# A change to a kernel

A Trainium2 kernel in Tile for eight cores. Each change is traced through the code before it is run; then its result is given, and at the end why.

## The inputs

From the reference program:

~~~python
kernel_name = 'mk_conv_seq_d1_conv_nchw512_r2_6f6ea7'
_drawn_inputs = setup_float32
def setup_float32(seed: int=0):
    np.random.seed(seed)
    _w = jnp.asarray
    def _rec_inputs():
        import jax
        import jax.numpy as jnp
        _gk = jax.random.key(0)
        x = 7.22e-05 + 1 * jax.random.normal(jax.random.fold_in(_gk, 1), (4, 256, 32, 32), jnp.float32)
        return x
    x = _rec_inputs()
    def _L0_conv_setup():
        import jax, jax.numpy as jnp
        import numpy as np
        N_HEADS = 4
        N_GROUPS = 32
        EPS = 1e-05
        def _group_norm(x, w, b):
            bsz, c, h, wd = x.shape
            xg = x.reshape(bsz, N_GROUPS, c // N_GROUPS, h, wd)
            mean = xg.mean(axis=(2, 3, 4), keepdims=True)
            var = xg.var(axis=(2, 3, 4), keepdims=True)
            xg = (xg - mean) * jax.lax.rsqrt(var + EPS)
            x = xg.reshape(bsz, c, h, wd)
            return x * w[None, :, None, None] + b[None, :, None, None]
        def _conv1x1(x, w, b):
            return jnp.einsum('bchw,oc->bohw', x, w) + b[None, :, None, None]
        key = jax.random.key(0)
        ks = jax.random.split(key, 6)
        c = 256
        x = jax.random.normal(ks[0], (4, c, 32, 32), dtype=jnp.float32)
        s = 1.0 / np.sqrt(c)
        wq = jax.random.normal(ks[1], (c, c), dtype=jnp.float32) * s
        wk = jax.random.normal(ks[2], (c, c), dtype=jnp.float32) * s
        wv = jax.random.normal(ks[3], (c, c), dtype=jnp.float32) * s
        wp = jax.random.normal(ks[4], (c, c), dtype=jnp.float32) * s
        zeros = jnp.zeros((c,), dtype=jnp.float32)
        return {'x': x, 'gn_w': jnp.ones((c,), dtype=jnp.float32), 'gn_b': zeros, 'wq': wq, 'bq': zeros, 'wk': wk, 'bk': zeros, 'wv': wv, 'bv': zeros, 'wp': wp, 'bp': zeros}
    _L0_conv_all = _L0_conv_setup()
    _L0_conv_in = {k: v for k, v in _L0_conv_all.items() if k in ('gn_w', 'gn_b', 'wq', 'bq', 'wk', 'bk', 'wv', 'bv', 'wp', 'bp')}
    del _L0_conv_all
    return {'x': x, 'L0_conv_gn_w': _L0_conv_in['gn_w'], 'L0_conv_gn_b': _L0_conv_in['gn_b'], 'L0_conv_wq': _L0_conv_in['wq'], 'L0_conv_bq': _L0_conv_in['bq'], 'L0_conv_wk': _L0_conv_in['wk'], 'L0_conv_bk': _L0_conv_in['bk'], 'L0_conv_wv': _L0_conv_in['wv'], 'L0_conv_bv': _L0_conv_in['bv'], 'L0_conv_wp': _L0_conv_in['wp'], 'L0_conv_bp': _L0_conv_in['bp']}
def setup_float32(seed=0):
    import zlib
    import numpy as np
    out = dict(_drawn_inputs(seed))
    spreads = {'L0_conv_gn_w': (1.0, 0.2),
     'L0_conv_gn_b': (0.0, 0.1),
     'L0_conv_bq': (0.0, 0.8),
     'L0_conv_bk': (0.0, 0.8),
     'L0_conv_bv': (0.0, 0.1),
     'L0_conv_bp': (0.0, 0.1)}
    factors = {}
    for name, (base, spread) in spreads.items():
        noise = np.random.default_rng([zlib.crc32(name.encode()), seed]).standard_normal(out[name].shape)
        drawn = base * np.exp(spread * noise) if base else spread * noise
        out[name] = jnp.asarray(drawn.astype(out[name].dtype))
    for name, factor in factors.items():
        out[name] = (out[name] * factor).astype(out[name].dtype)
    return out
def setup_inputs():
    return {k: jnp.asarray(v).astype(jnp.bfloat16) for k, v in setup_float32(0).items()}
~~~

## The kernel

This version passes the check below.

~~~python
import concourse.bass as bass
import concourse.mybir as mybir
from concourse.libnrt import PhysicalAddress, get_dma_mask_from_physical, logical_to_physical_core_id
BF = mybir.dt.bfloat16
F32 = mybir.dt.float32
AF = mybir.ActivationFunctionType
ALU = mybir.AluOpType
ET = mybir.EngineType
C = 256
T = 1024
NB = 4
ORDER = [("p", 0), ("p", 1), ("p", 2), ("o", 0), ("p", 3), ("o", 1), ("o", 2), ("o", 3)]
EPS = 1e-5
def input_shard_spec():
    return {
        "x": (("core_a", "core_b"), None, None, None),
        "L0_conv_wq": ("hbm", None),
        "L0_conv_wk": ("hbm", None),
        "L0_conv_wv": ("hbm", None),
        "L0_conv_bq": ("hbm",),
        "L0_conv_bk": ("hbm",),
        "L0_conv_bv": ("hbm",),
    }
def kernel(tc, ins, outs):
    nc = tc.nc
    x = ins["x"][:, :, :, :].rearrange("b (ct p) h w -> (b ct) p (h w)", p=128)
    out_v = outs[0][:, :, :, :].rearrange("b (ct p) h w -> p (b ct) (h w)", p=128)
    from contextlib import ExitStack
    with ExitStack() as st:
        cp = st.enter_context(tc.tile_pool(name="cp", bufs=1))
        ep = st.enter_context(tc.tile_pool(name="ep", bufs=6))
        pp = st.enter_context(tc.tile_pool(name="pp", bufs=4))
        sp = st.enter_context(tc.tile_pool(name="spsum", bufs=3, space=bass.MemoryType.PSUM))
        mp = st.enter_context(tc.tile_pool(name="mpsum", bufs=2, space=bass.MemoryType.PSUM))
        pieces = [(i, 0, 2) for i in range(NB - 1)] + [(NB - 1, 0, 1), (NB - 1, 1, 2)]
        recv = [cp.tile([128, 4, c1 - c0, 256], BF, name=f"recv{i}_{c0}") for i, c0, c1 in pieces]
        arecv = [cp.tile([128, 2, 128], BF, name=f"arecv{k}") for k in range(2)]
        cc = st.enter_context(
            tc.collective(replica_groups=[list(range(8))], shared_outs=[a[:] for a in arecv] + [r[:] for r in recv], sems=2 + len(pieces))
        )
        st.enter_context(tc.manual_schedule(engines={ET.PE, ET.Activation, ET.DVE}))
        mine = nc.tensor.partition_id() % 2
        theirs = 1 - mine
        xt = cp.tile([128, 2, T], BF, name="xt")
        vrow = cp.tile([6, 128], BF, name="vrow")
        vrow2 = cp.tile([3, 128], BF, name="vrow2")
        wn = {n: cp.tile([128, C], BF, name=n + "_n") for n in ("wq", "wk", "wv")}
        wpn = cp.tile([128, 2, C], BF, name="wp_n")
        def ld_x(eng, ct, hh):
            eng.dma_start(out=xt[:, ct, hh * 512 : hh * 512 + 512], in_=x[ct][:, hh * 512 : hh * 512 + 512])
        def ld_w(eng, n):
            eng.dma_start(out=wn[n][:], in_=ins["L0_conv_" + n][:, :])
        def ld_v(eng, n, r, k):
            eng.dma_start(out=vrow[r : r + k, :], in_=ins["L0_conv_" + n][:].rearrange("(k p) -> k p", p=128))
        def ld_v2(eng, n, r, k):
            eng.dma_start(out=vrow2[r : r + k, :], in_=ins["L0_conv_" + n][:].rearrange("(k p) -> k p", p=128))
        nc.scalar.preload_act_table(AF.Abs_reciprocal_sqrt)
        ld_x(nc.sync, 0, 0)
        ld_x(nc.scalar, 0, 1)
        ld_x(nc.sync, 1, 0)
        ld_x(nc.scalar, 1, 1)
        ld_w(nc.sync, "wk")
        ld_w(nc.sync, "wq")
        ld_w(nc.sync, "wv")
        ld_v(nc.sync, "bq", 4, 1)
        ld_v(nc.sync, "bk", 5, 1)
        nc.sync.dma_start(out=wpn[:], in_=ins["L0_conv_wp"][:, :].rearrange("(ot p) c -> p ot c", p=128))
        warm = cp.tile([128, 512], BF, name="warm")
        ident = cp.tile([128, 128], BF, name="ident")
        nc.vector.memset(ident[:], 1.0)
        gmat = cp.tile([128, 128], F32, name="gmat")
        nc.vector.memset(gmat[:], 0.125)
        nc.vector.memset(warm[:], 0.0)
        epsc = cp.tile([128, 1], F32, name="epsc")
        nc.vector.memset(epsc[:], EPS)
        nc.gpsimd.affine_select(out=ident[:], in_=ident[:], compare_op=ALU.is_equal, fill=0.0, base=0, pattern=[[-1, 128]], channel_multiplier=1)
        g3 = gmat[:].rearrange("p (g e) -> p g e", e=8)
        nc.gpsimd.affine_select(out=g3, in_=g3, compare_op=ALU.is_ge, fill=0.0, base=0, pattern=[[-8, 16], [0, 8]], channel_multiplier=1)
        nc.gpsimd.affine_select(out=g3, in_=g3, compare_op=ALU.is_ge, fill=0.0, base=7, pattern=[[8, 16], [0, 8]], channel_multiplier=-1)
        ld_v(nc.gpsimd, "gn_w", 0, 2)
        ld_v(nc.gpsimd, "gn_b", 2, 2)
        ld_v2(nc.gpsimd, "bv", 0, 1)
        ld_v2(nc.gpsimd, "bp", 1, 2)
        v_sb = cp.tile([128, 8, 2, 65], BF, name="v_sb")
        nc.gpsimd.memset(v_sb[:, :, :, 64:65], 1.0)
        wps = mp.tile([128, 512], F32, name="m")
        def spin(n, cols, off=0):
            for _ in range(n):
                nc.tensor.matmul(wps[:, 0:cols], lhsT=warm[:, 0:128], rhs=warm[:, 0:cols], start=True, stop=True)
        for off in (mine, theirs):
            nc.tensor.matmul(wps[:, 0:128], lhsT=warm[:, 0:128], rhs=warm[:, bass.ds(off * 128, 128)], start=True, stop=True)
        spin(5, 512)
        st6 = cp.tile([128, 3, 6], F32, name="st6")
        mv = cp.tile([128, 2], F32, name="mv")
        s2 = cp.tile([128, 2], F32, name="s2")
        sm = cp.tile([128, 2, 2], F32, name="sm")
        junk = cp.tile([128, 2, 512], BF, name="junk")
        nc.vector.bn_stats(out=st6[:, 0, :], in_=xt[:, 0, 0:512])
        nc.vector.bn_aggr(out=mv[:], in_=st6[:, 0, :])
        nc.scalar.activation(junk[:, 0, :], xt[:, 0, 512:1024], AF.Copy, scale=1.0 / 1024, accum_out=s2[:, 0:1])
        nc.scalar.activation(junk[:, 1, :], xt[:, 0, 512:1024], AF.Square, scale=1024.0**-0.5, accum_out=s2[:, 1:2])
        nc.vector.bn_stats(out=st6[:, 1, :], in_=xt[:, 1, 0:512])
        nc.vector.bn_stats(out=st6[:, 2, :], in_=xt[:, 1, 512:1024])
        half = cp.tile([128, 2], F32, name="half")
        nc.scalar.activation(half[:, 0:1], mv[:, 0:1], AF.Square, scale=0.5**0.5)
        nc.scalar.activation(half[:, 1:2], mv[:, 1:2], AF.Identity, scale=0.5, bias=half[:, 0:1])
        nc.scalar.activation(sm[:, 0, 0:1], mv[:, 0:1], AF.Identity, scale=0.5, bias=s2[:, 0:1])
        nc.scalar.activation(sm[:, 0, 1:2], half[:, 1:2], AF.Identity, bias=s2[:, 1:2])
        nc.vector.bn_aggr(out=sm[:, 1, :], in_=st6[:, 1:3, :].rearrange("p a b -> p (a b)"))
        nc.vector.scalar_tensor_tensor(out=sm[:, 1, 1:2], in0=sm[:, 1, 0:1], scalar=sm[:, 1, 0:1], in1=sm[:, 1, 1:2], op0=ALU.mult, op1=ALU.add)
        gps = mp.tile([128, 2, 2], F32, name="m")
        wT = sp.tile([128, 2, 3, 128], BF, name="s")
        for w, n in enumerate(("wk", "wq", "wv")):
            for ct in range(2):
                nc.tensor.transpose(wT[:, ct, w, :], wn[n][:, ct * 128 : ct * 128 + 128], ident[:])
        spin(1, 256)
        nc.tensor.matmul(gps[:].rearrange("p a b -> p (a b)"), lhsT=gmat[:], rhs=sm[:].rearrange("p a b -> p (a b)"), start=True, stop=True)
        vps = sp.tile([128, 6], BF, name="s")
        nc.tensor.transpose(vps[:], vrow[:], ident[0:6, 0:6])
        wr = cp.tile([128, 2, 3, 128], BF, name="wr")
        wt = cp.tile([128, 2, 3, 128], BF, name="wt")
        nvar = cp.tile([128, 2], F32, name="nvar")
        rstd = cp.tile([128, 2], F32, name="rstd")
        xn = [cp.tile([128, 2, 512], BF, name=f"xn{hh}") for hh in range(2)]
        vcol = cp.tile([128, 6], F32, name="vcol")
        vcol2 = cp.tile([128, 3], F32, name="vcol2")
        gbb = cp.tile([128, 2], BF, name="gbb")
        def centre(ct, hh):
            sl = slice(hh * 512, hh * 512 + 512)
            nc.vector.tensor_scalar(out=xn[hh][:, ct, :], in0=xt[:, ct, sl], scalar1=gps[:, ct, 0:1], scalar2=None, op0=ALU.subtract)
        for ct in range(2):
            nc.vector.tensor_scalar(out=nvar[:, ct : ct + 1], in0=gps[:, ct, 0:1], scalar1=gps[:, ct, 0:1], scalar2=gps[:, ct, 1:2], op0=ALU.mult, op1=ALU.subtract)
        nc.scalar.copy(wr[:], wT[:])
        nc.scalar.activation(rstd[:], nvar[:], AF.Abs_reciprocal_sqrt, scale=-1.0, bias=epsc[:])
        nc.scalar.copy(vcol[:], vps[:])
        nc.scalar.copy(gbb[:], vps[:, 2:4])
        nc.scalar.preload_act_table(AF.Exp)
        centre(0, 0)
        centre(1, 0)
        def scale_w(eng, ct, lo, hi):
            eng.tensor_scalar(out=wt[:, ct, lo:hi, :], in0=wr[:, ct, lo:hi, :], scalar1=rstd[:, ct : ct + 1], scalar2=vcol[:, ct : ct + 1], op0=ALU.mult, op1=ALU.mult)
        scale_w(nc.vector, 0, 0, 2)
        scale_w(nc.vector, 1, 0, 2)
        spin(20, 128)
        bps = mp.tile([128, 6], F32, name="m")
        for k, w in enumerate((1, 0, 2)):
            for ct in range(2):
                nc.tensor.matmul(bps[:, k : k + 1], lhsT=wr[:, ct, w, :], rhs=gbb[:, ct : ct + 1], start=(k == 0 and ct == 0), stop=(k == 2 and ct == 1), skip_group_check=True)
        bias = cp.tile([128, 3], F32, name="bias")
        nc.vector.tensor_tensor(out=bias[:, 0:2], in0=bps[:, 0:2], in1=vcol[:, 4:6], op=ALU.add)
        centre(0, 1)
        centre(1, 1)
        for ct in range(2):
            scale_w(nc.gpsimd, ct, 2, 3)
        k_sb = cp.tile([128, T], BF, name="k_sb")
        q_sb = cp.tile([128, 8, 128], BF, name="q_sb")
        def mm_k(ps, hh):
            for ct in range(2):
                nc.tensor.matmul(ps, lhsT=wt[:, ct, 0, :], rhs=xn[hh][:, ct, :], start=(ct == 0), stop=(ct == 1))
        def mm_q(ps, hh, which):
            for ct in range(2):
                xv = xn[hh][:, ct, :].rearrange("p (i r) -> p i r", r=256)
                nc.tensor.matmul(ps, lhsT=wt[:, ct, 1, :], rhs=xv[:, :, bass.ds(which * 128, 128)], start=(ct == 0), stop=(ct == 1))
        def ev_q(ps, b0, n):
            nc.vector.tensor_scalar(out=q_sb[:, b0 : b0 + n, :], in0=ps, scalar1=bias[:, 0:1], scalar2=None, op0=ALU.add)
        def mm_v(ps, hh, ts=range(4)):
            for t in ts:
                for ct in range(2):
                    nc.tensor.matmul(ps[:, t, :], lhsT=xn[hh][:, ct, t * 128 : t * 128 + 128], rhs=wt[:, ct, 2, :], start=(ct == 0), stop=(ct == 1))
        def ev_v(ps, t0):
            nc.vector.tensor_copy(v_sb[:, t0 : t0 + 4, :, 0:64], ps[:].rearrange("p t (h d) -> p t h d", d=64))
        s_t = {}
        e_t = {}
        av_t = {}
        def mm_s(n):
            b, g = n // 2, n % 2
            kind, i = ORDER[b]
            qb = i + NB * (kind == "o")
            s = s_t[n] = sp.tile([128, 2, 4, 128], F32, name="s")
            for t4 in range(4):
                t = 4 * g + t4
                for j in range(2):
                    nc.tensor.matmul(s[:, j, t4, :], lhsT=k_sb[64 * j : 64 * j + 64, t * 128 : t * 128 + 128], rhs=q_sb[64 * j : 64 * j + 64, qb, :], start=True, stop=True)
        def do_exp(n):
            e = e_t[n] = ep.tile([128, 2, 4, 128], BF, name="e")
            if n == 15:
                for lo, hi in ((0, 3), (3, 4)):
                    nc.scalar.activation(e[:, :, lo:hi], s_t[n][:, :, lo:hi], AF.Exp, scale=0.125)
            else:
                nc.scalar.activation(e[:], s_t[n][:], AF.Exp, scale=0.125)
        bank = {}
        def mm_av(n, k0=0, k1=4):
            b, g = n // 2, n % 2
            if b not in bank:
                bank[b] = mp.tile([128, 512], F32, name="m") if b < 7 else sp.tile([128, 512], F32, name="s")
            av = bank[b][:, 0:130].rearrange("p (j d) -> p j d", d=65)
            for t4 in range(k0, k1):
                for j in range(2):
                    nc.tensor.matmul(
                        av[:, j, :],
                        lhsT=e_t[n][:, j, t4, :],
                        rhs=v_sb[:, 4 * g + t4, j, :],
                        start=(g == 0 and t4 == 0 and j == 0),
                        stop=(g == 1 and t4 == 3 and j == 1),
                        skip_group_check=True,
                    )
        a_t = {}
        atp = cp.tile([128, NB, 128], BF, name="atp")
        ato = cp.tile([128, NB, 128], BF, name="ato")
        def norm(b):
            av = bank[b][:, 0:130].rearrange("p (j d) -> p j d", d=65)
            r = pp.tile([128, 2], F32, name="r")
            nc.vector.reciprocal(r[:], av[:, :, 64])
            a_t[b] = pp.tile([128, 2, 64], BF, name="a")
            nc.vector.tensor_tensor(out=a_t[b][:], in0=av[:, :, 0:64], in1=r[:].unsqueeze(2).to_broadcast([128, 2, 64]), op=ALU.mult)
        def transp(b):
            tps = bank[b][:, 128:256]
            nc.tensor.matmul(tps, lhsT=a_t[b][:].rearrange("p h d -> p (h d)"), rhs=ident[:], start=True, stop=True)
            kind, i = ORDER[b]
            dst = atp if kind == "p" else ato
            nc.vector.tensor_scalar(out=dst[:, i, :], in0=tps, scalar1=bias[:, 2:3], scalar2=None, op0=ALU.add)
        wpt = cp.tile([128, 2, 2, 128], BF, name="wpt")
        def wp_turn(b):
            ps = bank[b][:, 256:512].bitcast(BF).rearrange("p (a c) -> p a c", a=4)
            for k, off in enumerate((mine, theirs)):
                for ot in range(2):
                    nc.tensor.transpose(ps[:, 2 * k + ot, :], wpn[:, ot, bass.ds(off * 128, 128)], ident[:])
            return lambda: nc.vector.tensor_copy(wpt[:].rearrange("p a b c -> p (a b) c"), ps)
        def proj(i, b=None):
            if b is not None:
                ops = [bank[b][:, 256:384], bank[b][:, 384:512]]
            elif i == NB - 2:
                t = sp.tile([128, 512], F32, name="s")
                ops = [t[:, 0:128], t[:, 128:256]]
            else:
                ops = [mp.tile([128, 512], F32, name="m")[:, 0:128], sp.tile([128, 512], F32, name="s")[:, 0:128]]
            for k in range(b is not None, 3):
                for ot in range(2):
                    if k == 0:
                        xv = xt[:, ot, i * 256 : i * 256 + 256]
                        lhsT, rhs = ident[:], xv[:, bass.ds(mine * 128, 128)]
                        first = ot == 0 or i == NB - 1
                    elif k == 1:
                        lhsT, rhs = wpt[:, 1, ot, :], arecv[i // 2][:, i % 2, :]
                        first = False
                    else:
                        lhsT, rhs, first = wpt[:, 0, ot, :], ato[:, i, :], False
                    nc.tensor.matmul(ops[ot], lhsT=lhsT, rhs=rhs, start=first, stop=(k == 2), skip_group_check=True)
            if b is not None:
                return lambda: nc.vector.tensor_tensor(out=recv[i][:, 0, :, 0:128], in0=bank[b][:, 256:512].rearrange("p (o q) -> p o q", o=2), in1=xres[:, :, i, :], op=ALU.add)
            elif i == NB - 2:
                for ot in range(2):
                    nc.scalar.activation(recv[i][:, 0, ot, 0:128], ops[ot], AF.Identity, bias=vcol2[:, 1 + ot : 2 + ot])
            else:
                nc.scalar.activation(recv[i][:, 0, 0, 0:128], ops[0], AF.Identity, bias=vcol2[:, 1:2])
                nc.vector.tensor_scalar(out=recv[i + 1][:, 0, 0, 0:128], in0=ops[1], scalar1=vcol2[:, 2:3], scalar2=None, op0=ALU.add)
        pb = sp.tile([128, 2, 512], F32, name="s")
        pc = sp.tile([128, 2, 512], F32, name="s")
        q01 = sp.tile([128, 2, 128], F32, name="s")
        mm_k(pb[:, 0, :], 0)
        nc.scalar.activation(k_sb[:, 0:512], pb[:, 0, :], AF.Identity, bias=bias[:, 1:2])
        mm_q(q01[:], 0, theirs)
        ev_q(q01[:], 0, 2)
        nc.tensor.matmul(bps[:, 3:6], lhsT=vrow2[:], rhs=ident[0:3, 0:3], start=True, stop=True)
        nc.scalar.copy(vcol2[:], bps[:, 3:6])
        nc.scalar.activation(bias[:, 2:3], bps[:, 2:3], AF.Identity, bias=vcol2[:, 0:1])
        mm_k(pc[:, 0, :], 1)
        nc.vector.tensor_scalar(out=k_sb[:, 512:1024], in0=pc[:, 0, :], scalar1=bias[:, 1:2], scalar2=None, op0=ALU.add)
        q23 = mp.tile([128, 2, 128], F32, name="m")
        mm_q(q23[:], 1, theirs)
        ev_q(q23[:], 2, 2)
        mm_s(0)
        do_exp(0)
        va = mp.tile([128, 4, 128], F32, name="m")
        mm_v(va, 0, (0, 1))
        mm_s(1)
        do_exp(1)
        mm_v(va, 0, (2, 3))
        ev_v(va, 0)
        mm_s(2)
        vb = mp.tile([128, 4, 128], F32, name="m")
        mm_v(vb, 1)
        ev_v(vb, 4)
        mm_s(3)
        def own_q(hh, b):
            ps = bank[b][:, 256:512].rearrange("p (i q) -> p i q", i=2)
            mm_q(ps, hh, mine)
            return lambda: ev_q(ps, 4 + 2 * hh, 2)
        mine_p = nc.gpsimd.partition_id() % 2
        xres = cp.tile([128, 2, 2, 128], F32, name="xres")
        for ct in range(2):
            xv = xt[:, ct, 0:512].rearrange("p (i r) -> p i r", r=256)
            nc.gpsimd.tensor_scalar(out=xres[:, ct], in0=xv[:, :, bass.ds(mine_p * 128, 128)], scalar1=vcol2[:, 1 + ct : 2 + ct], scalar2=None, op0=ALU.add)
        def arms():
            for arm in tc.SwitchCoreId([ET.Pool, ET.SP], n=128):
                me, rank = int(arm) % 128, arm.logical % 8
                yield me, rank, [logical_to_physical_core_id(arm.logical - rank + r) for r in range(8)]
        def send(dst, src, sem, me, phys):
            a = PhysicalAddress.from_phys(phys)
            cc.remote_dma(dst, src, remote_sem=sem, pid=a.pnc, routing_id=a.rid, dma_engine_mask=get_dma_mask_from_physical(me, phys))
        def engines(src, dst):
            return bin(get_dma_mask_from_physical(src, dst)).count("1")
        def trade(k, me, rank, phys):
            other = phys[rank ^ 1]
            send(arecv[k][:], atp[:, 2 * k : 2 * k + 2, :], cc.sems[k], me, other)
            cc.wait_inc(cc.sems[k], engines(other, me), acquire=[arecv[k][:]])
        def gather(ks, me, rank, phys):
            for k in ks:
                i, c0, c1 = pieces[k]
                if rank:
                    for c in range(c1 - c0):
                        lo = 128 * (rank % 2)
                        send(recv[k][:, rank // 2, c, lo : lo + 128], recv[k][:, 0, c, 0:128], cc.sems[2 + k], me, phys[0])
                else:
                    cc.wait_inc(cc.sems[2 + k], (c1 - c0) * sum(engines(p, me) for p in phys[1:]), acquire=[recv[k][:]])
                    ov = out_v[:, :, i * 256 : i * 256 + 256].rearrange("p (b c) t -> p b c t", c=2)
                    nc.sync.dma_start(out=ov[:, :, c0:c1, :], in_=recv[k][:])
        for b in range(5):
            for n in (2 * b + 3, 2 * b + 4):
                if n > 3:
                    mm_s(n)
            for n in (2 * b + 2, 2 * b + 3):
                do_exp(n)
            if b:
                transp(b - 1)
            if b == 2:
                for arm in arms():
                    trade(0, *arm)
            mm_av(2 * b)
            mm_av(2 * b + 1)
            spare = {0: lambda: own_q(0, b), 1: lambda: own_q(1, b), 2: lambda: wp_turn(b), 4: lambda: proj(0, b)}.get(b)
            drain = spare() if spare else None
            norm(b)
            if drain:
                drain()
        mm_s(13)
        do_exp(12)
        do_exp(13)
        mm_av(10)
        transp(4)
        for arm in arms():
            gather([0], *arm)
            trade(1, *arm)
        mm_av(11)
        norm(5)
        mm_s(14)
        do_exp(14)
        mm_av(12)
        transp(5)
        mm_s(15)
        do_exp(15)
        drain = proj(1, 6)
        mm_av(13)
        norm(6)
        drain()
        mm_av(14)
        transp(6)
        mm_av(15, 0, 3)
        proj(2)
        mm_av(15, 3, 4)
        norm(7)
        transp(7)
        proj(3)
        for arm in arms():
            gather(range(1, len(pieces)), *arm)
~~~

## The check

Each version is built for the chip and then run in the instruction-level simulator with its race detector on. The run must end, and the outputs must be finite and agree with the reference within bounds. A version can fail by a data race, a semaphore race, a deadlock, NaN or inf, wrong values, a read of memory that it has not written, or a refusal by the build. The simulator fills memory that was never written with NaN and refuses most reads of bytes that still belong to an earlier tile. Tile gives a tile its slot at its first write; tiles of one tag take their slots in the order in which the code first writes them, while other ready work may be reordered; a deadlock over slots is found when the kernel is built. The race detector takes semaphore waits and drains, with what follows from them, as order. Queue order serves between TensorE's matmuls and transposes, except in the row-tile case below; on another engine it does not order a compute instruction's write after an earlier compute instruction's read, whatever the distance. It also counts as data races, when nothing orders them, two engines on one PSUM bank and 32-partition quadrant, reads included; two matmuls from different row tiles of one tiling mode into one bank and quadrant; and two Pool instructions in which different Q7 cores both read or both write the same 16 partitions, the cores being counted from each operand's start partition. A wait on an engine's compute instruction covers its earlier compute instructions. Most reads of SBUF or PSUM bytes last written under another tensor's name are refused, padding included.

## Change 1, to the kernel above

~~~diff
--- before.py
+++ after.py
@@ -11,6 +11,7 @@
 NB = 4
 ORDER = [("p", 0), ("p", 1), ("p", 2), ("o", 0), ("p", 3), ("o", 1), ("o", 2), ("o", 3)]
 EPS = 1e-5
+LIMIT_BITS = 0x44000000
 def input_shard_spec():
     return {
         "x": (("core_a", "core_b"), None, None, None),
@@ -218,7 +219,10 @@
             nc.tensor.matmul(tps, lhsT=a_t[b][:].rearrange("p h d -> p (h d)"), rhs=ident[:], start=True, stop=True)
             kind, i = ORDER[b]
             dst = atp if kind == "p" else ato
-            nc.vector.tensor_scalar(out=dst[:, i, :], in0=tps, scalar1=bias[:, 2:3], scalar2=None, op0=ALU.add)
+            if b < 3:
+                nc.vector.tensor_scalar(out=dst[:, i, :], in0=tps, scalar1=bias[:, 2:3], scalar2=None, op0=ALU.add)
+            else:
+                nc.vector.scalar_tensor_tensor(out=dst[:, i, :], in0=tps, scalar=bias[:, 2:3], in1=corr[:, i + NB * (kind == "o"), :], op0=ALU.add, op1=ALU.add)
         wpt = cp.tile([128, 2, 2, 128], BF, name="wpt")
         def wp_turn(b):
             ps = bank[b][:, 256:512].bitcast(BF).rearrange("p (a c) -> p a c", a=4)
@@ -280,17 +284,80 @@
         mm_s(2)
         vb = mp.tile([128, 4, 128], F32, name="m")
         mm_v(vb, 1)
+        def own_q(hh, b):
+            bank[b] = mp.tile([128, 512], F32, name="m")
+            ps = bank[b][:, 256:512].rearrange("p (i q) -> p i q", i=2)
+            mm_q(ps, hh, mine)
+            ev_q(ps, 4 + 2 * hh, 2)
+        own_q(0, 0)
         ev_v(vb, 4)
         mm_s(3)
-        def own_q(hh, b):
-            ps = bank[b][:, 256:512].rearrange("p (i q) -> p i q", i=2)
-            mm_q(ps, hh, mine)
-            return lambda: ev_q(ps, 4 + 2 * hh, 2)
+        own_q(1, 1)
+        ones = cp.tile([128, 1], BF, name="ones")
+        nc.gpsimd.memset(ones[:], 1.0)
+        big = cp.tile([128, 2, 1024], BF, name="big")
+        bsq = cp.tile([128, 2, 512], BF, name="bsq")
+        flag = cp.tile([1, 1], F32, name="flag")
+        bmax = cp.tile([128, 1], BF, name="bmax")
+        corr = cp.tile([128, 8, 128], F32, name="corr")
+        nc.gpsimd.memset(corr[:], 0.0)
+        def lengths(eng, k, t):
+            eng.tensor_tensor(out=big[:, k], in0=t, in1=t, op=ALU.mult)
+            nc.vector.tensor_tensor(out=bsq[:, k], in0=big[:, k, 0:512], in1=big[:, k, 512:1024], op=ALU.max)
+        def longest(b):
+            lps = bank[b][:, 480:496].rearrange("p (c j) -> p c j", j=2)
+            for c in range(8):
+                for j in range(2):
+                    nc.tensor.matmul(lps[:, c, j : j + 1], lhsT=bsq[64 * j : 64 * j + 64, c // 4, (c % 4) * 128 : (c % 4) * 128 + 128], rhs=ones[64 * j : 64 * j + 64, :], start=True, stop=True, skip_group_check=True)
+            nc.vector.tensor_reduce(out=bmax[:], in_=bank[b][:, 480:496], axis=mybir.AxisListType.X, op=ALU.max)
+        def longest2(b):
+            row = bank[b][0:1, 384:448].bitcast(BF)
+            nc.tensor.transpose(row, bmax[:], ident[:])
+            nc.vector.tensor_reduce(out=flag[:], in_=row, axis=mybir.AxisListType.X, op=ALU.max)
+        def exact(done, live, pending):
+            ss = sp.tile([128, 2, 512], F32, name="s")
+            pT = mp.tile([128, 8, 128], BF, name="m")
+            avs = mp.tile([128, 512], F32, name="m")
+            av = avs[:, 0:130].rearrange("p (j d) -> p j d", d=65)
+            p_sb = cp.tile([128, T], BF, name="p_sb")
+            pT_sb = cp.tile([128, 8, 128], BF, name="pT_sb")
+            top = cp.tile([128, 1], F32, name="top")
+            r = cp.tile([128, 2], F32, name="r_x")
+            a = cp.tile([128, 2, 64], BF, name="a_x")
+            for qb in range(8):
+                for j in range(2):
+                    rows = slice(64 * j, 64 * j + 64)
+                    for hh in range(2):
+                        nc.tensor.matmul(ss[:, hh, :], lhsT=q_sb[rows, qb, :], rhs=k_sb[rows, hh * 512 : hh * 512 + 512], start=True, stop=True)
+                    nc.vector.tensor_reduce(out=top[:], in_=ss[:], axis=mybir.AxisListType.XY, op=ALU.max)
+                    nc.vector.tensor_scalar(out=top[:], in0=top[:], scalar1=-0.125, scalar2=None, op0=ALU.mult)
+                    nc.scalar.activation(p_sb[:].rearrange("p (a b) -> p a b", a=2), ss[:], AF.Exp, scale=0.125, bias=top[:])
+                    for t in range(8):
+                        nc.tensor.transpose(pT[:, t, :], p_sb[:, t * 128 : t * 128 + 128], ident[:])
+                    nc.vector.tensor_copy(pT_sb[:], pT[:])
+                    for t in range(8):
+                        nc.tensor.matmul(av[:, j, :], lhsT=pT_sb[:, t, :], rhs=v_sb[:, t, j, :], start=(t == 0 and j == 0), stop=(t == 7 and j == 1), skip_group_check=True)
+                nc.vector.reciprocal(r[:], av[:, :, 64])
+                nc.vector.tensor_tensor(out=a[:], in0=av[:, :, 0:64], in1=r[:].unsqueeze(2).to_broadcast([128, 2, 64]), op=ALU.mult)
+                nc.tensor.matmul(avs[:, 128:256], lhsT=a[:].rearrange("p h d -> p (h d)"), rhs=ident[:], start=True, stop=True)
+                nc.vector.tensor_copy(corr[:, qb, :], avs[:, 128:256])
+            for b in range(done):
+                kind, i = ORDER[b]
+                dst = atp if kind == "p" else ato
+                nc.vector.tensor_scalar(out=dst[:, i, :], in0=corr[:, i + NB * (kind == "o"), :], scalar1=bias[:, 2:3], scalar2=None, op0=ALU.add)
+            for n in live:
+                nc.vector.memset(e_t[n][:], 1.0)
+            for n in pending:
+                nc.vector.memset(s_t[n][:], 0.0)
+            nc.vector.memset(q_sb[:], 0.0)
+            nc.vector.memset(v_sb[:, :, :, 0:64], 0.0)
         mine_p = nc.gpsimd.partition_id() % 2
         xres = cp.tile([128, 2, 2, 128], F32, name="xres")
         for ct in range(2):
             xv = xt[:, ct, 0:512].rearrange("p (i r) -> p i r", r=256)
             nc.gpsimd.tensor_scalar(out=xres[:, ct], in0=xv[:, :, bass.ds(mine_p * 128, 128)], scalar1=vcol2[:, 1 + ct : 2 + ct], scalar2=None, op0=ALU.add)
+        lengths(nc.vector, 0, k_sb[:])
+        lengths(nc.vector, 1, q_sb[:].rearrange("p a b -> p (a b)"))
         def arms():
             for arm in tc.SwitchCoreId([ET.Pool, ET.SP], n=128):
                 me, rank = int(arm) % 128, arm.logical % 8
@@ -319,16 +386,22 @@
             for n in (2 * b + 3, 2 * b + 4):
                 if n > 3:
                     mm_s(n)
-            for n in (2 * b + 2, 2 * b + 3):
-                do_exp(n)
+            do_exp(2 * b + 2)
             if b:
                 transp(b - 1)
-            if b == 2:
+            if b == 3:
+                limit = nc.values_load(flag[:].bitcast(mybir.dt.int32), min_val=-(2**31), max_val=2**31 - 1)
+                with tc.If(limit > LIMIT_BITS, preferred_fallthrough_block=False):
+                    exact(3, (6, 7, 8), (9, 10))
                 for arm in arms():
                     trade(0, *arm)
+            do_exp(2 * b + 3)
             mm_av(2 * b)
             mm_av(2 * b + 1)
-            spare = {0: lambda: own_q(0, b), 1: lambda: own_q(1, b), 2: lambda: wp_turn(b), 4: lambda: proj(0, b)}.get(b)
+            if b == 2:
+                longest(b)
+                longest2(b)
+            spare = {2: lambda: wp_turn(b), 4: lambda: proj(0, b)}.get(b)
             drain = spare() if spare else None
             norm(b)
             if drain:
~~~

### Trace

1. The diff, hunk by hunk.
   - `LIMIT_BITS = 0x44000000` is a new constant.
   - `transp` for `b >= 3` becomes a three-operand add that also reads `corr[:, i + NB * (kind == "o"), :]`.
   - `own_q` now creates `bank[b]` itself (tag "m", pool `mp`). It runs as `own_q(0, 0)` and `own_q(1, 1)` around `ev_v(vb, 4)` and `mm_s(3)`.
   - New `cp` tiles are `ones`, `big`, `bsq`, `flag`, `bmax`, `corr`, plus `p_sb`, `pT_sb`, `top`, `r_x` and `a_x` inside `exact`. New helpers are `lengths`, `longest`, `longest2` and `exact`.
   - Two `lengths` calls read `k_sb` and `q_sb`.
   - In the loop, `do_exp(2 * b + 3)` moves behind `transp`. `trade(0)` moves from b = 2 to b = 3, behind a `tc.If` on `flag`. `longest(2)` and `longest2(2)` follow `mm_av(5)`. The `spare` entries for 0 and 1 go.

2. Slots of tag "m" (2 buffers, one bank each). First writes run wps, gps, bps, q23, va, vb, bank0, bank1, bank2. Does bank0 wait on something later in the queues? It takes the slot of `va`, whose last reader `ev_v(va, 0)` stands earlier on VectorE. bank1 takes the slot of `vb`, read by `ev_v(vb, 4)` before `own_q(1, 1)`. bank2, first written by `mm_av(4)`, needs bank0 finished, and `transp(0)` at b = 1 does that. `mm_av` finds 0 and 1 already in `bank` and makes no second tile. No cycle is found.

3. Bits in bank0. `mm_q` writes columns 256:512 with its own start, and `mm_av(0)` later starts columns 0:130. The q group is already closed by its ct = 1 matmul, so a later bit clear costs it nothing, since the Trainium skill's PSUM page says that data stays when bits are cleared. `ev_q` and `mm_av` share a tensor and its bank, which Tile serializes between two engines. That closes.

4. Slots of tag "s" (3 buffers of two banks). At b = 3, `mm_s(9)` and `mm_s(10)` take the slots of s6 and s7, read by `do_exp(6)` and `do_exp(7)` at b = 2. `ss` in `exact` comes next and takes the slot of s8, read by `do_exp(8)` ahead of the `If`. `pT` takes bank1's slot and `avs` takes bank2's, whose last reader `transp(2)` is also ahead of the `If`. The moved `do_exp(9)` reads s9 after the branch, which the pending memsets expect. No cycle here either.

5. Operands of `lengths`. `k_sb[:]` is [128, 1024], `q_sb` rearranged is [128, 1024], and `big[:, k]` is [128, 1024]. All 8 blocks of `q_sb` are written by `ev_q` (blocks 0-1, 2-3, 4-5, 6-7) before the calls, the last two by the moved `own_q`. This is why `own_q` moved. `bsq` takes the maximum of the halves, [128, 512] for each k. Every byte is written under its name.

6. Is the branch taken? 0x44000000 as fp32 is 512.0. `flag` is the largest squared length over 64 channels after the elementwise maximum of two tokens. A channel has variance near 1 plus a squared bias near 0.64, so one token's sum is about 105, and the maximum of two is larger but around 200 at most on typical draws. It stays below 512, so the body is skipped and `corr` holds its Pool memset of 0.0. `transp` then adds zero.

7. If it were taken, `exact` fills `atp` blocks 0 to 2 (ORDER 0, 1, 2 are p0, p1, p2). It sets e6 to e8 to one, zeroes s9, s10, `q_sb` and the value columns, and leaves the ones column. The later averages are 0/1024, and `corr` supplies the result. The arithmetic is consistent.

8. `longest(2)` on bank2. Columns 480:496 are 16 fp32, viewed as (c, j) = (8, 2). `mm_av(4)` and `mm_av(5)` stand before it, so their group is closed, and columns 0:130 keep their data for `norm(2)`. The starts do no harm to values.

9. Its row tiles by hand. The line is `lhsT=bsq[64 * j : 64 * j + 64, ...], rhs=ones[64 * j : 64 * j + 64, :]`. For c = 0, j = 0, the contraction is on partitions 0-63, row tile 0, output column 480. For c = 0, j = 1, it is on partitions 64-127, row tile 64, output column 481. For c = 4 the same pair goes to columns 488 and 489, and for c = 7 to 494 and 495. All 16 outputs are [128, 1] over all four quadrants, and all lie in the one 2 KiB bank of `bank[2]`.

10. Does anything order the pair? Both instructions are on TensorE, back to back, with no reader between them until `tensor_reduce` after all sixteen. Queue order serves between TensorE instructions except across row tiles, and these are two row tiles of the same 64-row mode. The Trainium skill's PSUM page says that two TensorE writes from different row tiles of one tiling mode into one bank and quadrant raise the collision, with silently wrong sums at 1 to 2 columns per matmul. Tile adds no wait between these two TensorE instructions, which write one tile. This stays open: it is a race.

11. Contrast with `mm_s`. It also alternates j over partitions 0-63 and 64-127, but its output `s[:, j, t4, :]` strides 4 × 128 × 4 = 2048 bytes in j, so each row tile has its own bank. `lps[:, c, j : j + 1]` puts j innermost in one bank, so that separation is missing. In `exact`, `ss[:, hh, :]` shares banks across j, but transposes and reads separate the two rounds.

12. `longest2`. `bmax` [128, 1] transposes to [1, 128] bf16 in `bank[b][0:1, 384:448].bitcast(BF)`, which is 64 words, 128 elements. The VectorE reads before and after it are tracked by the tensor's bank. `wp_turn(2)` later rewrites 256:512 and waits for those reads. `flag` is fp32, bitcast to int32 for the compare. This closes.

13. Moved `trade(0)`. `atp` blocks 0 and 1 come from `transp(0)` and `transp(1)`, ahead of b = 3. The receiver `proj(0, 4)` comes at b = 4, behind it on every core. Semaphore counts are unchanged.

14. Weighing. The only fault found is in `longest`. It is on the executed path at b = 2, in every core and on every schedule, since `longest` is unconditional there and the sixteen matmuls alternate row tiles in one bank. Slots, values and the branch hold. The remaining doubt is whether the build accepts the new conditional. The forecast is a data race on bank2 between matmuls of row tiles 0 and 64.

Verdict before the run: it fails with a data race (chance of passing: 6 in 100).

### Result

The version failed with a data race.

~~~text
concourse.bass_interp.WorkerRaceCondition: Worker process crashed during simulation: 1 (exit code 1), 2 (exit code 1), 3 (exit code 1), 4 (exit code 1), 5 (exit code 1), 6 (exit code 1), 7 (exit code 1), 8 (exit code 1)
Worker 1 raised bass_rust.PsumBankConflict: PSUM bank conflict (core 0): PE WRITE(m_459) and the earlier PE WRITE(m_459) both use PSUM bank 6, partitions 0-31, and nothing orders them: the earlier instruction is PE instruction #387 and engine PE is only synchronized with PE instructions through #319. PSUM collision: two Tensor Engine matmuls from different row tiles (stationary operands at SBUF partitions 0 and 64, tiling mode 64x128) write the same PSUM bank quadrant (partitions 0-127 and 0-127) without ordering. The PE array runs different row tiles of one tiling mode concurrently; on trn2 t [cut]
Prior Instruction I-476 :  PE Matmult out=[dt.float32@m_459_set+480:[[512, 128], [1, 1]]] in=[dt.bfloat16@ones_341_set:[[1, 64], [1, 1]], dt.bfloat16@bsq_344_set:[[1024, 64], [1, 128]]] start_tensor_calc=True stop_tensor_calc=True tile_size=(64, 128) tile_position=(0, 0) ldweights=False  layer=timed_kernel
Current Instruction I-477 :  PE Matmult out=[dt.float32@m_459_set+481:[[512, 128], [1, 1]]] in=[dt.bfloat16@ones_341_set+64:[[1, 64], [1, 1]], dt.bfloat16@bsq_344_set+65536:[[1024, 64], [1, 128]]] start_tensor_calc=True stop_tensor_calc=True tile_size=(64, 128) tile_position=(64, 0) ldweights=False  layer=timed_kernel
Prior Instruction Traceback:
File "kernel.py", line 402, in kernel
longest(b)
File "kernel.py", line 311, in longest
nc.tensor.matmul(lps[:, c, j : j + 1], lhsT=bsq[64 * j : 64 * j + 64, c // 4, (c % 4) * 128 : (c % 4) * 128 + 128], rhs=ones[64 * j : 64 * j + 64, :], start=True, stop=True, skip_group_check=True)
~~~

## Trying a fix

Steps 9 and 10 found it: I-476 (`m_459` column 480, tile position (0, 0)) and I-477 (column 481, (64, 0)) are `longest`'s c = 0 pair, j = 0 and 1. A two-column `ones` mask separates the heads within one full-height matmul per c, without row tiles.

~~~diff
--- before.py
+++ after.py
@@ -294,6 +294,8 @@
         mm_s(3)
         own_q(1, 1)
-        ones = cp.tile([128, 1], BF, name="ones")
-        nc.gpsimd.memset(ones[:], 1.0)
+        ones = cp.tile([128, 2], BF, name="ones")
+        nc.vector.memset(ones[:], 0.0)
+        nc.vector.memset(ones[0:64, 0:1], 1.0)
+        nc.vector.memset(ones[64:128, 1:2], 1.0)
         big = cp.tile([128, 2, 1024], BF, name="big")
         bsq = cp.tile([128, 2, 512], BF, name="bsq")
@@ -308,6 +310,5 @@
             lps = bank[b][:, 480:496].rearrange("p (c j) -> p c j", j=2)
             for c in range(8):
-                for j in range(2):
-                    nc.tensor.matmul(lps[:, c, j : j + 1], lhsT=bsq[64 * j : 64 * j + 64, c // 4, (c % 4) * 128 : (c % 4) * 128 + 128], rhs=ones[64 * j : 64 * j + 64, :], start=True, stop=True, skip_group_check=True)
+                nc.tensor.matmul(lps[:, c, :], lhsT=bsq[:, c // 4, (c % 4) * 128 : (c % 4) * 128 + 128], rhs=ones[:], start=True, stop=True, skip_group_check=True)
             nc.vector.tensor_reduce(out=bmax[:], in_=bank[b][:, 480:496], axis=mybir.AxisListType.X, op=ALU.max)
         def longest2(b):
~~~

All eight matmuls contract over 128 partitions, so queue order serves. The zeros in `ones` keep each head's sum apart, and columns 480:496 are still all written. The mask's memsets run on VectorE, so no two Q7 cores write the same partitions. The main risk is a fault after I-477 that the first one hid, in `longest2`, the load of `flag` or the `tc.If`; the build accepted these, but the run had not reached them. Chance of passing: 83 in 100.

The patched version passed the check.

The passing run confirms that full-height matmuls on one row tile need no more than queue order, and that nothing behind the first fault fails the check; the patched version was not run on a chip. The patch cures the fault without a wait between the matmuls. It gives up the two independent 64-row matmuls per `c` and keeps the rest of the change. Its two hunks were tested together.

## Why change 1 failed

The deciding rule stands in the check's text and on the Trainium skill's PSUM page: queue order does not separate TensorE writes from different row tiles of one tiling mode into one bank and quadrant. Before the change no `longest` existed, and `mm_s` kept its two row tiles in separate banks.

A chip would meet the fault too: the PSUM page reports silently wrong sums at 1 to 2 columns per matmul. The width here is 1, and `flag` is computed from them.

The trace in hindsight. The trace's forecast was right, and steps 9, 10 and 11 hold. Step 6, "around 200 at most on typical draws", rested on an estimate rather than a computed length, and the passing run does not show which way its branch went. The failing run had already settled the doubt left in step 14: it reached the simulator, so the build accepts the `tc.If` and finds no deadlock in the slot orders of steps 2 and 4. If the branch was skipped, the pass did not exercise the body of `exact` that step 7 traces.

To carry over. When a change splits a TensorE contraction over row tiles of one tiling mode, check that outputs of different row tiles go to different PSUM banks or quadrants, or have a wait or an explicit drain between them; disjoint columns of one bank are not enough.
